# A change to a kernel

A Trainium2 kernel in Tile. Each change is traced through the code before it is run; then its result is given, and at the end why.

## The inputs

From the reference program:

~~~python
kernel_name = 'mk_hybrid_d2_jaxref_r8_1f246b'
~~~

The reference program's inputs, by name, type and shape:

~~~text
L0_attn_a_x: float32 [4, 1024, 128]
L0_attn_a_Wq: float32 [128, 1024]
L0_attn_a_Wk: float32 [128, 1024]
L0_attn_a_Wv: float32 [128, 1024]
L0_attn_a_Wo: float32 [1024, 128]
L0_attn_a_bo: float32 [128]
L0_attn_b_ln_w: float32 [128]
L0_attn_b_ln_b: float32 [128]
L0_attn_b_uv_w: float32 [640, 128]
L0_attn_b_uv_b: float32 [640]
L0_attn_b_gamma: float32 [2, 128]
L0_attn_b_beta: float32 [2, 128]
L0_attn_b_w: float32 [127]
L0_attn_b_o_w: float32 [128, 256]
L0_attn_b_o_b: float32 [128]
L0_ffn_Wr: float32 [128, 8]
L0_ffn_W1: float32 [8, 128, 512]
L0_ffn_b1: float32 [8, 512]
L0_ffn_W2: float32 [8, 512, 128]
L0_ffn_b2: float32 [8, 128]
L1_attn_a_ln_gamma: float32 [128]
L1_attn_a_ln_beta: float32 [128]
L1_attn_a_W_in: float32 [512, 128]
L1_attn_a_conv_w: float32 [256, 1, 4]
L1_attn_a_conv_b: float32 [256]
L1_attn_a_W_xproj: float32 [48, 256]
L1_attn_a_W_dt: float32 [256, 16]
L1_attn_a_b_dt: float32 [256]
L1_attn_a_A_log: float32 [256, 16]
L1_attn_a_D_param: float32 [256]
L1_attn_a_W_out: float32 [128, 256]
L1_attn_b_W_attn: float32 [128, 384]
L1_attn_b_b_attn: float32 [384]
L1_attn_b_W_proj: float32 [128, 128]
L1_attn_b_b_proj: float32 [128]
L1_ffn_w_gate: int32 [384, 128]
L1_ffn_w_up: int32 [384, 128]
L1_ffn_w_down: int32 [128, 384]
~~~

## The kernel

This version passes the check below. Parts that the changes do not touch are left out, as marked.

~~~python
import math
from contextlib import ExitStack
import numpy as np
import concourse.bass as bass
import concourse.tile as tile
from concourse import mybir
from concourse._compat import with_exitstack
from concourse.masks import make_identity
F32 = mybir.dt.float32
BF16 = mybir.dt.bfloat16
I32 = mybir.dt.int32
AF = mybir.ActivationFunctionType
ALU = mybir.AluOpType
AX = mybir.AxisListType
PSUM = bass.MemoryType.PSUM
DRAM = bass.MemoryType.DRAM
P = 128
B = 4
T = 1024
C = 128
NC = T // P
EPS = 1e-5
HEADS = 16
DH_A = 64
DH_B = 8
NEXP = 8
TOPK = 2
FF = 512
CAP = int(T / NEXP * 1.25)
# ... lines 30 to 33 left out
D_CONV = 4
DT_RANK = 16
HID = 384
MASKED = -3.0e38
SPAN = T - P
def _log1p():
    n = 10
    at = 0.5 + 0.5 * np.cos(np.pi * (np.arange(n) + 0.5) / n)
# ... lines 42 to 44 left out
class Kernel:
    def __init__(self, ctx: ExitStack, tc: tile.TileContext, ins: dict, out):
        self.tc, self.nc, self.ins, self.out = tc, tc.nc, ins, out
        nc = self.nc
        self.const = ctx.enter_context(tc.tile_pool(name="const", bufs=1))
        self.dram = ctx.enter_context(tc.tile_pool(name="dram", bufs=1, space=DRAM))
# ... lines 51 to 54 left out
        self.ident = self.const.tile([P, P], F32, name="ident")
# ... lines 56 to 59 left out
    def load(self, pool, name, shape=None, src=None, dtype=F32, engine=None):
        ap = self.ins[name] if src is None else src
        t = pool.tile(list(shape or ap.shape), dtype, name="w_" + name)
        (engine or self.nc.sync).dma_start(t, ap)
        return t
# ... lines 65 to 89 left out
    def transposed(self, psum, out, in_, weight=None, bias=None):
        nc = self.nc
        for h in range(2):
            pt = psum.tile([P, 512], F32, tag="pt", name="pt")
            for c in range(4):
                nc.tensor.transpose(pt[:, c * P : (c + 1) * P], in_[:, h * 4 + c, :], self.ident)
            dst = out[:, h * 512 : (h + 1) * 512]
            if weight is None:
                self.evacuate(dst, pt)
            else:
                nc.vector.tensor_scalar(dst, pt, weight, bias, ALU.mult, ALU.add)
    def order(self):
        last = []
        def pin(ins):
            if last:
                self.tc.add_manual_dep(
                    ins.ins, last[0].ins.name,
                    mybir.DependencyInfo(mybir.DependencyClass.NoSync, mybir.DependencyReason.DATA),
                    reason="order",
                )
            last[:] = [ins]
            return ins
        return pin
    def xb(self, b):
        return self.x[:, b * NC : (b + 1) * NC, :]
class AttentionA:
    Q = 2
    NQ = NC // 2
    NS = 3
# ... lines 119 to 128 left out
    def __call__(self):
        k, tc, nc = self.k, self.k.tc, self.k.nc
        wq, wk, wv, wo, bo = self.wq, self.wk, self.wv, self.wo, self.bo
        Q, NQ, NS, NP = self.Q, self.NQ, self.NS, HEADS // 2
        scale = 1.0 / math.sqrt(DH_A)
        with self.stack as ctx:
            one = ctx.enter_context(tc.tile_pool(name="a_one", bufs=1))
            sb = ctx.enter_context(tc.tile_pool(name="a_sb", bufs=2))
# ... lines 137 to 141 left out
            ident_b = one.tile([P, P], BF16, name="ident_b")
            make_identity(nc, ident_b)
            mask = one.tile([P, T], BF16, name="mask")
# ... lines 145 to 166 left out
                xl = one.tile([P, NC, C], F32, tag="xl", name="xl")
# ... lines 168 to 171 left out
                xts[b] = sb.tile([P, T], F32, tag="xt", name="xt")
# ... lines 173 to 188 left out
                def features(to, w, h):
                    half = slice(h * 512, (h + 1) * 512)
                    ps = ps_m.tile([P, 512], F32, tag="m", name="ps")
                    pe(nc.tensor.matmul(ps, w[:, cols], xts[b][:, half], start=True, stop=True))
                    if w is wq:
                        nc.scalar.mul(to[:, half], ps, scale)
                    else:
                        nc.vector.tensor_copy(to[:, half], ps)
                def values(h):
                    ps = ps_m.tile([P, 2, 2 * P], F32, tag="m", name="ps")
                    for c in range(2):
                        j = h * 2 + c
                        pe(nc.tensor.matmul(
                            ps[:, c, :], xts[b][:, j * P : (j + 1) * P], wv[:, g * P : (g + 2) * P],
                            start=True, stop=True,
                        ))
                    k.evacuate(both[:, h * 2 : h * 2 + 2, :], ps)
# ... lines 206 to 218 left out
                def product(h):
                    half = slice(h * 512, (h + 1) * 512)
                    ps = ps_m.tile([P, 512], F32, tag="m", name="ps")
                    pe(nc.tensor.matmul(ps, wo[:, g, :], ot[:, half], start=True, stop=True))
                    if g == 0:
                        nc.vector.tensor_copy(acc[:, half], ps)
                    else:
                        nc.vector.tensor_tensor(acc[:, half], ps, acc[:, half], ALU.add)
# ... lines 227 to 239 left out
                tops = sb.tile([P, 2, Q, 2], F32, tag="tops", name="tops", bufs=3)
# ... lines 241 to 271 left out
                        parts = sb.tile([P, NS, 2, Q], BF16, tag="parts", name="parts", bufs=4)
                        rest = sb.tile([P, 2, Q], F32, tag="rest", name="rest")
# ... lines 274 to 286 left out
            def ahead():
                while done[0] < done[1] + self.LEAD:
                    got = next(first, 0)
                    if got is None:
                        pieces.pop(0)[1]()
                    elif got:
                        done[0] += got
                    else:
                        break
            before, waiting = [], []
            def outputs(n, gq):
                p, parts = units.pop((n, gq))
                last = (gq + 1) * Q - 1
                for step in range(gq + 1):
                    products = []
                    for jb in (2 * step, 2 * step + 1):
# ... lines 303 to 309 left out
                        pt = sb.tile([P, 2, Q * P], F32, tag=f"pt{jb % 2}", name="pt")
# ... lines 311 to 321 left out
                    while waiting:
                        waiting.pop(0)()
# ... lines 324 to 329 left out
                    waiting.append(
# ... lines 331 to 337 left out
            def product(n, gq, o, products, last, at_end):
                for jb, lo, pt in products:
                    for h in range(2):
                        feats = slice(h * DH_A, (h + 1) * DH_A)
                        pe(nc.tensor.matmul(
                            o[feats, 0, lo:], pairs[n]["v"][:, jb, feats], pt[:, h, lo:],
                            start=jb == 0, stop=jb == last,
                        ))
                if at_end:
                    if gq == 0:
                        pairs[n]["o"] = sb.tile([P, T], F32, tag="ot", name="ot")
                    share = sb.tile([P, Q * P], F32, tag="share", name="share")
                    nc.scalar.copy(share, o[:, 1])
                    nc.vector.tensor_tensor(
                        pairs[n]["o"][:, gq * Q * P : (gq + 1) * Q * P], o[:, 0], share, ALU.mult
                    )
# ... lines 354 to 366 left out
            while waiting:
                while before:
                    before.pop(0)()
                waiting.pop(0)()
# ... lines 371 to 373 left out
class Mixture:
    def __init__(self, k: Kernel):
# ... lines 376 to 391 left out
        self.before = w.tile([P, P], F32, name="before")
        nc.gpsimd.memset(self.before, 1.0)
        nc.gpsimd.affine_select(
            out=self.before, in_=self.before, compare_op=ALU.is_gt, fill=0.0, base=0,
            pattern=[[1, P]], channel_multiplier=-1,
# ... lines 397 to 399 left out
    def __call__(self):
        k, tc, nc, ex = self.k, self.k.tc, self.k.nc, self
        NB = B * CAP
        with ExitStack() as ctx:
            one = ctx.enter_context(tc.tile_pool(name="m_one", bufs=1))
            sb = ctx.enter_context(tc.tile_pool(name="m_sb", bufs=2))
            dram = ctx.enter_context(tc.tile_pool(name="m_dram", bufs=1, space=DRAM))
            buf = one.tile([P, NEXP, B, CAP], F32, name="buf")
            rows = one.tile([P, B, NC, TOPK], I32, name="rows")
            share = one.tile([P, B, NC, TOPK], F32, name="share")
            y_rows = dram.tile([NEXP * NB, C], F32, name="y_rows")
            def route(b, xt, psum):
# ... lines 412 to 421 left out
                top = column("top8")
# ... lines 423 to 430 left out
                hot, prob, first = [], [], []
# ... lines 432 to 463 left out
                for n in range(TOPK):
                    mine = sb.tile(shape, F32, tag="mine", name="mine")
                    nc.vector.tensor_tensor(mine, hot[n], pos, ALU.mult)
                    at = column(f"at{n}")
# ... lines 468 to 499 left out
            with tc.tile_pool(name="m_psum", bufs=2, space=PSUM) as psum, tc.tile_pool(
                name="m_acc", bufs=1, space=PSUM
            ) as accs:
                for b in range(B):
                    xl = sb.tile([P, NC, C], F32, tag="xl", name="xl")
                    k.normalize(xl, k.xb(b))
                    xt = sb.tile([P, T], F32, tag="xt", name="xt")
                    k.transposed(psum, xt, xl)
                    dispatch(b, xl, route(b, xt, psum), accs)
            with tc.tile_pool(name="m_ph", bufs=4, space=PSUM) as ps_h, tc.tile_pool(
                name="m_py", bufs=4, space=PSUM
            ) as ps_y:
                half = NB // 2
                for e in range(NEXP):
                    src = buf[:, e, :, :].rearrange("p b s -> p (b s)")
                    hid = sb.tile([P, FF // P, NB], F32, tag="hid", name="hid")
                    for g in range(FF // P):
                        for h in range(2):
# ... lines 518 to 523 left out
                            bias = ex.b1[:, e * (FF // P) + g : e * (FF // P) + g + 1]
# ... lines 525 to 530 left out
                        ps = ps_y.tile([P, C], F32, tag="py", name="py")
# ... lines 532 to 540 left out
                for b in range(B):
                    for c in range(NC):
                        xc = k.x[:, b * NC + c, :]
                        for n in range(TOPK):
                            got = sb.tile([P, C], F32, tag="got", name="got", bufs=8)
# ... lines 546 to 552 left out
class GatedAttention:
    def __init__(self, k: Kernel):
        self.k, nc, w = k, k.nc, k.const
        self.bias = self.relative_bias()
# ... lines 557 to 563 left out
    def relative_bias(self):
# ... lines 565 to 568 left out
        with k.tc.tile_pool(name="rel", bufs=1) as pool:
            dram = k.dram.tile([P, pitch], F32, name="rel_rows")
# ... lines 571 to 578 left out
        bias = k.const.tile([P, T + SPAN], F32, name="rel_bias")
        nc.sync.dma_start(bias, bass.AP(dram.tensor, P - 1, [[pitch - 1, P], [1, T + SPAN]]))
        return bias
    def __call__(self):
        k, tc, nc = self.k, self.k.tc, self.k.nc
        uvw, uvb, uvb_v, ln, gb = self.uvw, self.uvb, self.uvb_v, self.ln, self.gb
        ow, ob, bias = self.ow, self.ob, self.bias
        with ExitStack() as ctx:
            one = ctx.enter_context(tc.tile_pool(name="g_one", bufs=1))
            cos, sin = k.load(one, "cosT"), k.load(one, "sinT")
            sb = ctx.enter_context(tc.tile_pool(name="g_sb", bufs=2))
            ps_t = ctx.enter_context(tc.tile_pool(name="g_pt", bufs=2, space=PSUM))
            ps_s = ctx.enter_context(tc.tile_pool(name="g_ps", bufs=2, space=PSUM))
# ... lines 592 to 594 left out
            scale = 1.0 / math.sqrt(128)
            def prepare(b):
                xl = sb.tile([P, NC, C], F32, tag="xl", name="xl")
# ... lines 598 to 604 left out
                xt = sb.tile([P, T], F32, tag="xt", name="xt")
                k.transposed(ps_t, xt, xn, ln[:, 0:1], ln[:, 1:2])
                ut = one.tile([P, NE, T], F32, tag="ut", name="ut")
                base = one.tile([P, T], F32, tag="base", name="base")
                for g in (0, 1, 4):
                    for h in range(2):
                        half = slice(h * 512, (h + 1) * 512)
                        ps = ps_t.tile([P, 512], F32, tag="pt", name="ps")
# ... lines 613 to 619 left out
                    ps = ps_t.tile([P, 2, E_GAU], F32, tag="pt", name="ps")
# ... lines 621 to 629 left out
                turned = []
# ... lines 631 to 642 left out
            def attend(b, ut, v, q, kk):
                gated = one.tile([P, NE, T], F32, tag="gated", name="gated")
                for h in range(2):
                    half = slice(h * 512, (h + 1) * 512)
                    acc = [ps_a.tile([P, 512], F32, tag=f"acc{e}", name="acc") for e in range(NE)]
                    waiting = None
                    def product(j, r, acc=acc):
                        for e in range(NE):
                            nc.tensor.matmul(
                                acc[e], v[:, j, e * P : (e + 1) * P], r, start=j == 0, stop=j == NC - 1
                            )
                    for j in range(NC):
                        ps = ps_s.tile([P, 512], F32, tag="s", name="ps")
                        nc.tensor.matmul(ps, kk[:, j * P : (j + 1) * P], q[:, half], start=True, stop=True)
                        r = sb.tile([P, 512], F32, tag="r", name="r", bufs=3)
                        y = h * 512 - j * P + SPAN
                        nc.vector.scalar_tensor_tensor(
                            r, ps, scale, bias[:, y : y + 512], ALU.mult, ALU.add
                        )
                        nc.scalar.activation(r, r, AF.Relu)
                        nc.scalar.activation(r, r, AF.Square)
                        if waiting is not None:
                            product(*waiting)
                        waiting = (j, r)
                    product(*waiting)
                    for e in range(NE):
                        nc.vector.tensor_tensor(gated[:, e, half], acc[e], ut[:, e, half], ALU.mult)
                for c in range(NC):
                    ps = ps_t.tile([P, 512], F32, tag="pt", name="ps")
                    for e in range(NE):
                        nc.tensor.matmul(
                            ps[:, :C], gated[:, e, c * P : (c + 1) * P], ow[:, e, :],
                            start=e == 0, stop=e == NE - 1,
                        )
                    xc = k.x[:, b * NC + c, :]
                    nc.vector.tensor_tensor(xc, ps[:, :C], xc, ALU.add)
            for b in range(B):
                attend(b, *prepare(b))
class StateSpace:
# ... lines 682 to 697 left out
    def with_taps(self, pool, psum):
        k, nc, NG = self.k, self.k.nc, self.NG
        out = pool.tile([P, D_CONV, D_INNER], F32, name="w_taps")
        for g in range(NG):
            cols = slice(g * P, (g + 1) * P)
            ps = psum.tile([P, T], F32, tag="pt", name="ps")
            nc.tensor.transpose(ps[:, :C], self.w_in[:, cols], k.ident)
            rows = pool.tile([P, D_CONV, C], F32, tag="tap_rows", name="tap_rows")
            for t in range(D_CONV):
                nc.vector.tensor_scalar(rows[:, t, :], ps[:, :C], self.per[:, g, t : t + 1], None, ALU.mult)
            ps = psum.tile([P, T], F32, tag="pt", name="ps")
# ... lines 709 to 714 left out
        e = tmp.tile([P, NC, C], F32, tag="xl", name="e").rearrange("p c d -> p (c d)")
        acc = tmp.tile([P, NC, C], F32, tag="xn", name="acc").rearrange("p c d -> p (c d)")
        nc.scalar.activation(e, ps, AF.Abs, bias=bias)
        nc.scalar.activation(out, ps, AF.Relu, bias=bias)
        nc.scalar.activation(e, e, AF.Exp, scale=-1.0)
# ... lines 720 to 726 left out
    def __call__(self):
        k, tc, nc, NG = self.k, self.k.tc, self.k.nc, self.NG
        per = self.per
        PAD = D_CONV - 1
        NPROJ = DT_RANK + 2 * D_STATE
        with ExitStack() as ctx:
            one = ctx.enter_context(tc.tile_pool(name="s_one", bufs=1))
            sb = ctx.enter_context(tc.tile_pool(name="s_sb", bufs=2))
            dram = ctx.enter_context(tc.tile_pool(name="s_dram", bufs=2, space=DRAM))
            ps_t = ctx.enter_context(tc.tile_pool(name="s_pt", bufs=1, space=PSUM))
            ps_h = ctx.enter_context(tc.tile_pool(name="s_ph", bufs=2, space=PSUM))
# ... lines 738 to 740 left out
            xt = one.tile([P, PAD + T], F32, name="xt")
            nc.gpsimd.memset(xt[:, :PAD], 0.0)
            ready = {}
            def prepare(b):
                xl = one.tile([P, NC, C], F32, tag="xl", name="xl")
# ... lines 746 to 751 left out
                ps = ps_t.tile([P, T], F32, tag="pt", name="ps")
# ... lines 753 to 761 left out
                    ps = ps_t.tile([P, T], F32, tag="pt", name="ps")
# ... lines 763 to 770 left out
                    ps = ps_t.tile([P, T], F32, tag="pt", name="ps")
# ... lines 772 to 779 left out
                ps = ps_t.tile([P, T], F32, tag="pt", name="ps")
                for half in HALVES:
                    for g in range(NG):
                        nc.tensor.matmul(
                            ps[:NPROJ, half], self.w_x[:, g, :], u[:, g, half], start=g == 0, stop=g == NG - 1
                        )
                nc.scalar.copy(proj, ps[:NPROJ, :])
                b_rows = dram.tile([D_STATE, T], F32, tag="b_rows", name="b_rows")
                nc.sync.dma_start(b_rows, proj[DT_RANK : DT_RANK + D_STATE, :])
                ps = ps_t.tile([P, NC, NPROJ], F32, tag="pt", name="ps")
                for c in range(NC):
                    nc.tensor.transpose(ps[:, c, :], proj[:, c * P : (c + 1) * P], k.ident[:NPROJ, :NPROJ])
                by_time = sb.tile([P, NC, D_STATE], F32, tag="by_time", name="by_time")
                nc.scalar.copy(by_time, ps[:, :, DT_RANK + D_STATE :])
# ... lines 794 to 796 left out
                yield
                for g in range(NG):
                    ps = ps_t.tile([P, T], F32, tag="pt", name="ps")
                    for half in HALVES:
                        nc.tensor.matmul(
                            ps[:, half], self.w_dt[:, g * P : (g + 1) * P], proj[:DT_RANK, half],
                            start=True, stop=True,
                        )
                    yield from self.softplus(delta[:, g, :], ps, per[:, g, D_CONV + 1 : D_CONV + 2], one)
                    nc.vector.tensor_tensor(du[:, g, :], delta[:, g, :], u[:, g, :], ALU.mult)
                    yield
            def scan(b, meanwhile):
                gate, u, b_rows, by_time, delta, du = ready.pop(b)
                acc = ps_y.tile([P, NC, D_INNER], F32, tag="y", name="acc")
                for n in range(D_STATE):
                    bs = sb.tile([P, T], F32, tag="bs", name="bs")
                    nc.sync.dma_start(bs, b_rows[n : n + 1, :].to_broadcast([P, T]))
                    states = []
                    for g in range(NG):
                        decay = sb.tile([P, T], F32, tag="decay", name="decay")
                        nc.scalar.activation(decay, delta[:, g, :], AF.Exp, scale=self.a[:, g, n : n + 1])
                        st = sb.tile([P, T], F32, tag="st", name="st", bufs=4)
                        nc.vector.tensor_tensor(st, du[:, g, :], bs, ALU.mult)
                        nc.vector.tensor_tensor_scan(st, decay, st, 0.0, ALU.mult, ALU.add)
                        states.append(st)
                    for c in range(0, NC, 2):
                        ps = ps_h.tile([P, 2, D_INNER], F32, tag="h", name="ps")
                        for m in range(2):
                            for g in range(NG):
                                nc.tensor.transpose(
                                    ps[:, m, g * P : (g + 1) * P], states[g][:, (c + m) * P : (c + m + 1) * P],
                                    k.ident,
# ... lines 829 to 832 left out
                        nc.tensor.matmul(
                            acc[:, c : c + 2, :].rearrange("p c d -> p (c d)"), k.ident,
                            hc.rearrange("p c d -> p (c d)"), start=n == 0, stop=n == D_STATE - 1,
                        )
                    next(meanwhile, None)
                for _ in meanwhile:
                    pass
                y_rows = one.tile([P, NC, D_INNER], F32, tag="y_rows", name="y_rows")
                for c in range(0, NC, 4):
                    nc.scalar.copy(y_rows[:, c : c + 4, :], acc[:, c : c + 4, :])
                for g in range(NG):
                    ps = ps_t.tile([P, T], F32, tag="pt", name="ps")
                    for c in range(NC):
                        nc.tensor.transpose(
                            ps[:, c * P : (c + 1) * P], y_rows[:, c, g * P : (g + 1) * P], k.ident
                        )
                    y = u[:, g, :]
                    nc.vector.scalar_tensor_tensor(
                        y, y, per[:, g, D_CONV + 2 : D_CONV + 3], ps, ALU.mult, ALU.add
                    )
                    nc.vector.tensor_tensor(y, y, gate[:, g, :], ALU.mult)
                ps = ps_t.tile([P, NC, C], F32, tag="pt", name="ps")
# ... lines 855 to 860 left out
                nc.vector.tensor_tensor(k.xb(b), ps, k.xb(b), ALU.add)
            for _ in prepare(0):
                pass
            for b in range(B):
                scan(b, prepare(b + 1) if b + 1 < B else iter(()))
class GatedFFN:
    def __init__(self, k: Kernel):
# ... lines 868 to 870 left out
        self.up = self.scaled("wuT", [P, HID], k.ins["wuT"])
        self.down = self.scaled("wdT", [P, NG, C], k.ins["wdT"].rearrange("(g p) c -> p g c", p=P))
    def scaled(self, name, shape, src):
        k = self.k
        with k.tc.tile_pool(name="int_" + name, bufs=1) as pool:
            whole = k.load(pool, name, shape, src, I32)
            t = k.const.tile(shape, F32, name="f_" + name)
            k.nc.vector.tensor_scalar(t, whole, float(np.float32(1.0 / 127.0)), None, ALU.mult)
        return t
    def __call__(self):
        k, tc, nc, NG = self.k, self.k.tc, self.k.nc, self.NG
        with ExitStack() as ctx:
            sb = ctx.enter_context(tc.tile_pool(name="f_sb", bufs=2))
            ps_t = ctx.enter_context(tc.tile_pool(name="f_pt", bufs=2, space=PSUM))
            ps_f = ctx.enter_context(tc.tile_pool(name="f_pf", bufs=2, space=PSUM))
            ps_o = ctx.enter_context(tc.tile_pool(name="f_po", bufs=2, space=PSUM))
            for b in range(B):
                xl = sb.tile([P, NC, C], F32, tag="xl", name="xl")
                k.normalize(xl, k.xb(b))
                xt = sb.tile([P, T], F32, tag="xt", name="xt")
                k.transposed(ps_t, xt, xl)
                for h in range(2):
                    half = slice(h * 512, (h + 1) * 512)
                    hid = sb.tile([P, NG, 512], F32, tag="hid", name="hid")
                    for g in range(NG):
                        cols = slice(g * P, (g + 1) * P)
                        pg = ps_f.tile([P, 512], F32, tag="gate", name="pg")
                        nc.tensor.matmul(pg, self.gate[:, cols], xt[:, half], start=True, stop=True)
                        pu = ps_f.tile([P, 512], F32, tag="up", name="pu")
                        nc.tensor.matmul(pu, self.up[:, cols], xt[:, half], start=True, stop=True)
                        nc.scalar.activation(hid[:, g, :], pg, AF.Silu)
                        nc.vector.tensor_tensor(hid[:, g, :], hid[:, g, :], pu, ALU.mult)
                    for c in range(4):
                        ps = ps_o.tile([P, C], F32, tag="o", name="ps")
                        for g in range(NG):
                            nc.tensor.matmul(
                                ps, hid[:, g, c * P : (c + 1) * P], self.down[:, g, :],
                                start=g == 0, stop=g == NG - 1,
                            )
                        xc = k.x[:, b * NC + h * 4 + c, :]
                        nc.vector.tensor_tensor(xc, ps, xc, ALU.add)
class AttentionB:
    G = 4
    NS = 3
    ROWS = NS * NS * DH_B
    FULL = ROWS + NS
    VW = 32
    NB = 3
    def __init__(self, k: Kernel):
        self.k, w = k, k.const
        self.wq_t = k.load(w, "WqbT")
        self.wk_t = k.load(w, "WkbT")
        self.wv = k.load(w, "Wvb")
        self.rot = k.load(w, "rot")
        self.b_qk = k.load(w, "bqk")
        self.b_v = k.broadcast_row(w, "bv", C)
        self.wp = k.load(w, "Wproj")
        self.bp = k.broadcast_row(w, "bproj", C)
    def __call__(self):
        k, tc, nc = self.k, self.k.tc, self.k.nc
        G, NS, ROWS, FULL, VW = self.G, self.NS, self.ROWS, self.FULL, self.VW
        NGR, NB, VS = HEADS // G, self.NB, DH_B + 1
        by_feature = "c (g a d) -> c g d a"
# ... lines 934 to 960 stand in the diff
                nc.vector.memset(k4[n][64:P], -1.0)
            vx = [one.tile([P, NC, HEADS * VS + VW - VS], F32, name=f"vx_{n}") for n in range(2)]
            for n in range(2):
                nc.gpsimd.memset(vx[n], 1.0)
            turned = []
            for n, src in enumerate((self.wq_t, self.wk_t)):
                ps = ps_t.tile([P, C], F32, tag="pt", name="ps")
                nc.tensor.matmul(ps, src, self.rot, start=True, stop=True)
                w = one.tile([P, C], F32, name=f"w_turned{n}")
                nc.vector.tensor_copy(
                    w.rearrange("c (g d a) -> c g d a", g=NGR, d=DH_B),
                    ps.rearrange(by_feature, g=NGR, d=DH_B),
                )
                turned.append(w)
            bias = one.tile([P, 2], F32, name="b_turned")
            ps = ps_t.tile([P, 2], F32, tag="pt", name="ps")
            rot = one.tile([P, C], F32, name="rot_by_feature")
            nc.vector.tensor_copy(
                rot.rearrange("c (g d a) -> c g d a", g=NGR, d=DH_B),
                self.rot.rearrange(by_feature, g=NGR, d=DH_B),
            )
# ... lines 982 to 1040 stand in the diff
            def maxima(at):
                qq, kk = q4[at % NB], k4[at % NB]
                for hq in range(2):
                    tops = sb.tile([P, 2, G, 4], F32, tag="tops", name="tops")
                    for n in range(4):
# ... lines 1046 to 1172 stand in the diff
LOADS = [AttentionA, GatedAttention, GatedFFN, StateSpace, AttentionB, Mixture]
@with_exitstack
def kernel_body(ctx: ExitStack, tc: tile.TileContext, ins: dict, out: bass.AP):
    k = Kernel(ctx, tc, ins, out)
    made = {layer: layer(k) for layer in LOADS if layer in LAYERS}
    for layer in LAYERS:
        made[layer]()
    for b in range(B):
        tc.nc.sync.dma_start(
            out[b * T : (b + 1) * T, :].rearrange("(c p) d -> p c d", p=P), k.xb(b)
        )
def rope_tables():
    half = C // 2
    freq = (10000.0 ** (np.arange(half) / half)).astype(np.float32)
    angle = (freq[:, None] * np.arange(T, dtype=np.float32)[None, :]).astype(np.float64)
    cos, sin = np.cos(angle).astype(np.float32), np.sin(angle).astype(np.float32)
    return np.concatenate([cos, cos]), np.concatenate([-sin, sin])
def head_rotation():
    theta = np.float32(1.0) / np.float32(10000.0) ** (np.arange(0, DH_B, 2, dtype=np.float32) / DH_B)
    angle = np.arange(HEADS, dtype=np.float32)[:, None] * theta[None, :]
    cos, sin = np.cos(angle).reshape(-1), np.sin(angle).reshape(-1)
    even, odd = np.arange(0, C, 2), np.arange(1, C, 2)
    rot = np.zeros((C, C), np.float32)
    rot[even, even], rot[odd, even] = cos, -sin
    rot[odd, odd], rot[even, odd] = cos, sin
    return rot
def laid_out(i: dict) -> dict:
    f = np.ascontiguousarray
    cos, sin = rope_tables()
    return {
        "x": f(i["L0_attn_a_x"].reshape(B * T, C)),
# ... lines 1204 to 1244 left out
        "heads": np.repeat(np.eye(HEADS, dtype=np.float32), DH_B, axis=0),
# ... lines 1246 to 1253 left out
def build(arrays):
# ... lines 1255 to 1260 left out
    out = nc.dram_tensor("out_0_dram", (B * T, C), F32, kind="ExternalOutput").ap()
# ... lines 1262 to 1264 left out
def kernel(**inputs):
# ... lines 1266 to 1269 left out
    return r.results[0]["out_0_dram"].reshape(B, T, C)
~~~

## The check

Each version is built for the chip and then run in the instruction-level simulator with its race detector on. The run must end, and the outputs must be finite and agree with the reference within bounds. A version can fail by a data race, a semaphore race, a deadlock, NaN or inf, wrong values, a read of memory that it has not written, or a refusal by the build. The simulator fills memory that was never written with NaN and refuses most reads of bytes that still belong to an earlier tile. Tile gives a tile its slot at its first write; tiles of one tag take their slots in the order in which the code first writes them, while other ready work may be reordered; a deadlock over slots is found when the kernel is built. The race detector takes semaphore waits and drains, with what follows from them, as order. Queue order serves between TensorE's matmuls and transposes, except in the row-tile case below; on another engine it does not order a compute instruction's write after an earlier compute instruction's read, whatever the distance. It also counts as data races, when nothing orders them, two engines on one PSUM bank and 32-partition quadrant, reads included; two matmuls from different row tiles of one tiling mode into one bank and quadrant; and two Pool instructions in which different Q7 cores both read or both write the same 16 partitions, the cores being counted from each operand's start partition. A wait on an engine's compute instruction covers its earlier compute instructions. Most reads of SBUF or PSUM bytes last written under another tensor's name are refused, padding included.

## Change 1, to the kernel above

~~~diff
--- before.py
+++ after.py
@@ -934,27 +934,29 @@
         with ExitStack() as ctx:
             one = ctx.enter_context(tc.tile_pool(name="b_one", bufs=1))
             sb = ctx.enter_context(tc.tile_pool(name="b_sb", bufs=2))
+            dram = ctx.enter_context(tc.tile_pool(name="b_dram", bufs=4, space=DRAM))
             ps_s = ctx.enter_context(tc.tile_pool(name="b_ps", bufs=2, space=PSUM))
             ps_x = ctx.enter_context(tc.tile_pool(name="b_px", bufs=2, space=PSUM))
-            pe = k.order()
             ps_o = ctx.enter_context(tc.tile_pool(name="b_po", bufs=1, space=PSUM))
             ps_t = ctx.enter_context(tc.tile_pool(name="b_pt", bufs=1, space=PSUM))
-            parts = [k.dram.tile([NGR, NS, DH_B, G, T], BF16, name=f"b_parts{m}") for m in range(2)]
+            pe = k.order()
+            parts = [
+                [k.dram.tile([NGR, NS, DH_B, G, T], BF16, name=f"b_parts{m}_{n}") for m in range(2)]
+                for n in range(2)
+            ]
             scale = 1.0 / math.sqrt(DH_B)
             ident_b = one.tile([P, P], BF16, name="ident_b")
             make_identity(nc, ident_b)
-            mask = one.tile([P, 512], BF16, name="mask")
-            nc.gpsimd.memset(mask, 0.0)
-            nc.gpsimd.affine_select(
-                out=mask[:, 512 - P :], in_=mask[:, 512 - P :], compare_op=ALU.is_ge, fill=MASKED, base=0,
-                pattern=[[-1, P]], channel_multiplier=1,
-            )
-            later = one.tile([P, P], BF16, name="later")
-            nc.gpsimd.memset(later, 0.0)
-            nc.gpsimd.affine_select(
-                out=later, in_=later, compare_op=ALU.is_ge, fill=MASKED, base=0, pattern=[[1, P]],
-                channel_multiplier=-1,
-            )
+            masks = []
+            for n, (step, up) in enumerate(((-1, 1), (1, -1))):
+                m = one.tile([P, P], BF16, name=f"mask{n}")
+                nc.gpsimd.memset(m, 0.0)
+                nc.gpsimd.affine_select(
+                    out=m, in_=m, compare_op=ALU.is_ge, fill=MASKED, base=0, pattern=[[step, P]],
+                    channel_multiplier=up,
+                )
+                masks.append(m)
+            by_query, by_key = masks
             q4 = [one.tile([P, G, T], BF16, name=f"q4_{n}") for n in range(NB)]
             k4 = [one.tile([P, G, T], BF16, name=f"k4_{n}") for n in range(NB)]
             for n in range(NB):
@@ -982,59 +984,71 @@
             nc.tensor.matmul(ps, rot, self.b_qk, start=True, stop=True)
             nc.vector.tensor_copy(bias, ps)
             outs = {}
+            pieces, later = [], []
             def prepare(b):
                 xl = one.tile([P, NC, C], F32, tag="xl", name="xl")
                 k.normalize(xl, k.xb(b))
-                xt = one.tile([P, T], F32, tag="xt", name="xt")
-                k.transposed(ps_t, xt, xl)
                 nc.gpsimd.tensor_tensor(
                     k.xb(b), k.xb(b), self.bp.unsqueeze(1).to_broadcast([P, NC, C]), ALU.add
                 )
-                for m, w in enumerate(turned):
-                    full = one.tile([P, T], F32, tag=f"full{m}", name="full")
+                xt = one.tile([P, T], F32, tag="xt", name="xt")
+                outs[b] = sb.tile([P, NC, C], F32, tag="o", name="o_all")
+                def across(h):
+                    ps = ps_t.tile([P, 512], F32, tag="pt", name="ps")
+                    for c in range(4):
+                        pe(nc.tensor.transpose(ps[:, c * P : (c + 1) * P], xl[:, h * 4 + c, :], k.ident))
+                    nc.scalar.copy(xt[:, h * 512 : (h + 1) * 512], ps)
+                def features(m, h, full):
+                    half = slice(h * 512, (h + 1) * 512)
+                    ps = ps_t.tile([P, 512], F32, tag="pt", name="ps")
+                    pe(nc.tensor.matmul(ps, turned[m], xt[:, half], start=True, stop=True))
+                    if m == 0:
+                        nc.vector.tensor_scalar(full[:, half], ps, bias[:, 0:1], scale, ALU.add, ALU.mult)
+                    else:
+                        nc.scalar.activation(full[:, half], ps, AF.Identity, bias=bias[:, 1:2])
+                    if h == 0:
+                        return
                     split = nc.gpsimd if m == 0 else nc.vector
-                    for h in range(2):
-                        half = slice(h * 512, (h + 1) * 512)
-                        ps = ps_t.tile([P, 512], F32, tag="pt", name="ps")
-                        nc.tensor.matmul(ps, w, xt[:, half], start=True, stop=True)
-                        if m == 0:
-                            nc.vector.tensor_scalar(full[:, half], ps, bias[:, 0:1], scale, ALU.add, ALU.mult)
-                        else:
-                            nc.scalar.activation(full[:, half], ps, AF.Identity, bias=bias[:, 1:2])
                     for i in range(NS):
                         part = sb.tile([P, T], BF16, tag=f"part{m}", name="part")
                         split.tensor_copy(part, full)
                         if i + 1 < NS:
                             split.tensor_tensor(full, full, part, ALU.subtract)
-                        nc.sync.dma_start(parts[m][:, i].rearrange("g d a t -> g (d a) t"), part)
-                for h in range(2):
+                        nc.sync.dma_start(parts[b % 2][m][:, i].rearrange("g d a t -> g (d a) t"), part)
+                def values(h):
                     ps = ps_t.tile([P, 4, C], F32, tag="pt", name="ps")
                     for c in range(4):
                         j = h * 4 + c
-                        nc.tensor.matmul(
+                        pe(nc.tensor.matmul(
                             ps[:, c, :], xt[:, j * P : (j + 1) * P], self.wv, start=True, stop=True
-                        )
+                        ))
                     for c in range(4):
+                        to = vx[b % 2][:, h * 4 + c, : HEADS * VS].rearrange("p (n d) -> p n d", d=VS)
                         nc.vector.tensor_tensor(
-                            vx[b % 2][:, h * 4 + c, : HEADS * VS].rearrange("p (n d) -> p n d", d=VS)[:, :, :DH_B],
-                            ps[:, c, :].rearrange("p (n d) -> p n d", d=DH_B),
+                            to[:, :, :DH_B], ps[:, c, :].rearrange("p (n d) -> p n d", d=DH_B),
                             self.b_v.rearrange("p (n d) -> p n d", d=DH_B), ALU.add,
                         )
-                outs[b] = sb.tile([P, NC, C], F32, tag="o", name="o_all")
+                pieces.extend([lambda: across(0), lambda: across(1)])
+                for m in (1, 0):
+                    full = one.tile([P, T], F32, tag=f"full{m}", name="full")
+                    pieces.extend(lambda h=h, m=m, full=full: features(m, h, full) for h in range(2))
+                pieces.extend([lambda: values(0), lambda: values(1)])
             def load(at):
                 b, g = units[at]
-                if g == 0:
-                    prepare(b)
+                q_parts, k_parts = parts[b % 2]
                 part = DH_B * G * T
                 nc.gpsimd.dma_start(
                     k4[at % NB][:ROWS],
-                    bass.AP(parts[1].tensor, parts[1].offset + g * NS * part, [[0, NS], [G * T, NS * DH_B], [1, G * T]]),
+                    bass.AP(
+                        k_parts.tensor, k_parts.offset + g * NS * part,
+                        [[0, NS], [G * T, NS * DH_B], [1, G * T]],
+                    ),
                 )
                 for i in range(NS):
                     nc.gpsimd.dma_start(
                         q4[at % NB][i * NS * DH_B : (i + 1) * NS * DH_B],
                         bass.AP(
-                            parts[0].tensor, parts[0].offset + (g * NS + i) * part,
+                            q_parts.tensor, q_parts.offset + (g * NS + i) * part,
                             [[0, NS], [G * T, DH_B], [1, G * T]],
                         ),
                     )
@@ -1046,127 +1060,157 @@
                         ib = hq * 4 + n
                         for half in range(hq + 1):
                             lo, hi = half * 512, min(half * 512 + 512, (ib + 1) * P)
-                            for a in range(G):
-                                s = ps_s.tile([P, 512], F32, tag="s", name="s")
-                                pe(nc.tensor.matmul(
-                                    s[:, : hi - lo], qq[:ROWS, a, ib * P : (ib + 1) * P], kk[:ROWS, a, lo:hi],
-                                    start=True, stop=True,
-                                ))
-                                top = tops[:, half, a, n : n + 1]
-                                if half < hq:
-                                    nc.vector.tensor_reduce(top, s, AX.X, ALU.max)
-                                else:
-                                    masked = sb.tile([P, 512], BF16, tag="masked", name="masked")
-                                    nc.vector.tensor_tensor_reduce(
-                                        masked[:, : hi - lo], s[:, : hi - lo], mask[:, 512 - hi + lo :], 1.0,
-                                        -3.4e38, ALU.add, ALU.max, top,
-                                    )
-                                yield (hi - lo) // P
-                    if hq:
-                        nc.vector.tensor_tensor(tops[:, 0], tops[:, 0], tops[:, 1], ALU.max)
-                    split = sb.tile([P, NS, G, 4], BF16, tag="split", name="split")
-                    rest = sb.tile([P, G, 4], F32, tag="rest", name="rest")
-                    nc.gpsimd.tensor_copy(split[:, 0], tops[:, 0])
-                    nc.gpsimd.tensor_tensor(rest, tops[:, 0], split[:, 0], ALU.subtract)
-                    nc.gpsimd.tensor_copy(split[:, 1], rest)
-                    nc.gpsimd.tensor_tensor(split[:, 2], rest, split[:, 1], ALU.subtract)
+                            for two in range(0, G, 2):
+                                s = ps_s.tile([P, 2, 512], F32, tag="s", name="s")
+                                for a in range(2):
+                                    pe(nc.tensor.matmul(
+                                        s[:, a, : hi - lo], qq[:ROWS, two + a, ib * P : (ib + 1) * P],
+                                        kk[:ROWS, two + a, lo:hi], start=True, stop=half < hq,
+                                    ))
+                                    if half == hq:
+                                        pe(nc.tensor.matmul(
+                                            s[:, a, hi - lo - P : hi - lo], ident_b, by_query,
+                                            start=False, stop=True,
+                                        ))
+                                nc.vector.tensor_reduce(
+                                    tops[:, half, two : two + 2, n], s[:, :, : hi - lo], AX.X, ALU.max
+                                )
+                                if n == 3 and half == hq and two + 2 == G:
+                                    subtracted(qq, tops, hq)
+                                yield 2 * (hi - lo) // P
+            def subtracted(qq, tops, hq):
+                if hq:
+                    nc.vector.tensor_tensor(tops[:, 0], tops[:, 0], tops[:, 1], ALU.max)
+                split = sb.tile([P, NS, G, 4], BF16, tag="split", name="split")
+                rest = sb.tile([P, G, 4], F32, tag="rest", name="rest")
+                nc.gpsimd.tensor_copy(split[:, 0], tops[:, 0])
+                nc.gpsimd.tensor_tensor(rest, tops[:, 0], split[:, 0], ALU.subtract)
+                nc.gpsimd.tensor_copy(split[:, 1], rest)
+                nc.gpsimd.tensor_tensor(split[:, 2], rest, split[:, 1], ALU.subtract)
+                def across():
                     ps = ps_t.tile([NS * G * 4, P], BF16, tag="pt", name="ps")
-                    nc.tensor.transpose(ps, split.rearrange("p s a n -> p (s a n)"), ident_b)
+                    pe(nc.tensor.transpose(ps, split.rearrange("p s a n -> p (s a n)"), ident_b))
                     rows = sb.tile([NS * G * 4, P], BF16, tag="rows", name="rows")
                     nc.vector.tensor_copy(rows, ps)
-                    for i in range(NS):
-                        for a in range(G):
-                            nc.sync.dma_start(
-                                qq[ROWS + i : ROWS + i + 1, a, hq * 512 : (hq + 1) * 512],
-                                rows[(i * G + a) * 4 : (i * G + a + 1) * 4],
-                            )
-            waiting = []
+                    there = dram.tile([NS * G * 4, P], BF16, tag="rows", name="rows_there")
+                    nc.sync.dma_start(there, rows)
+                    nc.sync.dma_start(
+                        qq[ROWS:FULL, :, hq * 512 : (hq + 1) * 512],
+                        there.rearrange("(s a n) t -> s a (n t)", s=NS, a=G),
+                    )
+                later.append(across)
+            waiting, stream, done = [], [], [0, 0]
+            def ahead(upto):
+                while stream and done[0] < upto:
+                    got = next(stream[0], None)
+                    if got is None:
+                        stream.pop(0)
+                    else:
+                        done[0] += got
             def attend(at):
                 b, g = units[at]
                 qq, kk = q4[at % NB], k4[at % NB]
+                def heads(p, jb, hq, lo, first):
+                    for a in range(first, first + 2):
+                        x = ps_x.tile([P, 512], F32, tag="x", name="x")
+                        pe(nc.tensor.matmul(
+                            x[:, lo:], kk[:FULL, a, jb * P : (jb + 1) * P],
+                            qq[:FULL, a, hq * 512 + lo : (hq + 1) * 512], start=True, stop=jb < hq * 4,
+                        ))
+                        if jb >= hq * 4:
+                            pe(nc.tensor.matmul(x[:, lo : lo + P], ident_b, by_key, start=False, stop=True))
+                        nc.scalar.activation(p[:, a, lo:], x[:, lo:], AF.Exp)
                 for hq in range(2):
-                    o = ps_o.tile([P, 512], F32, tag="o", name="o")
                     last = hq * 4 + 3
+                    o = None
                     for jb in range(last + 1):
+                        pieces[:0], later[:] = later, []
                         lo = max(0, jb * P - hq * 512)
+                        w = (512 - lo) // P
                         p = sb.tile([P, G, 512], F32, tag="p", name="p")
-                        for two in range(0, G, 2):
-                            x = ps_x.tile([P, 2, 512], F32, tag="x", name="x")
-                            for a in range(2):
-                                pe(nc.tensor.matmul(
-                                    x[:, a, lo:], kk[:FULL, two + a, jb * P : (jb + 1) * P],
-                                    qq[:FULL, two + a, hq * 512 + lo : (hq + 1) * 512],
-                                    start=True, stop=jb < hq * 4,
-                                ))
-                                if jb >= hq * 4:
-                                    pe(nc.tensor.matmul(
-                                        x[:, a, lo : lo + P], ident_b, later, start=False, stop=True
-                                    ))
-                            nc.scalar.activation(p[:, two : two + 2, lo:], x[:, :, lo:], AF.Exp)
-                            yield (512 - lo) // P
+                        heads(p, jb, hq, lo, 0)
+                        ahead(done[1] + 2 * w)
                         while waiting:
                             waiting.pop()()
-                            yield (512 - lo) // P * 2
+                        if o is None:
+                            o = ps_o.tile([P, 512], F32, tag="o", name="o")
+                        heads(p, jb, hq, lo, 2)
+                        if pieces:
+                            pieces.pop(0)()
+                        done[1] += 4 * w
+                        ahead(done[1])
                         waiting.append(
-                            lambda b=b, g=g, hq=hq, o=o, jb=jb, last=last, lo=lo, p=p: values(b, g, hq, o, jb, last, lo, p)
+                            lambda hq=hq, o=o, jb=jb, last=last, lo=lo, p=p: values(b, g, hq, o, jb, last, lo, p)
                         )
             def values(b, g, hq, o, jb, last, lo, p):
                 for a in range(G):
+                    first = (g * G + a) * VS
                     pe(nc.tensor.matmul(
-                        o[a * VW : (a + 1) * VW, lo:], vx[b % 2][:, jb, (g * G + a) * VS : (g * G + a) * VS + VW], p[:, a, lo:],
+                        o[a * VW : (a + 1) * VW, lo:], vx[b % 2][:, jb, first : first + VW], p[:, a, lo:],
                         start=jb == 0, stop=jb == last,
                     ))
                 if jb < last:
                     return
                 turned_o = sb.tile([P, 512], F32, tag="turned_o", name="turned_o")
                 nc.scalar.copy(turned_o, o)
-                ps = ps_t.tile([P, 4, G, VW], F32, tag="pt", name="ps")
-                for c in range(4):
-                    nc.tensor.transpose(
-                        ps[:, c].rearrange("p a v -> p (a v)"), turned_o[:, c * P : (c + 1) * P], k.ident
+                def across():
+                    ps = ps_t.tile([P, 4, G, VW], F32, tag="pt", name="ps")
+                    for c in range(4):
+                        pe(nc.tensor.transpose(
+                            ps[:, c].rearrange("p a v -> p (a v)"), turned_o[:, c * P : (c + 1) * P], k.ident
+                        ))
+                    r = sb.tile([P, 4, G], F32, tag="r", name="r")
+                    nc.vector.reciprocal(r, ps[:, :, :, DH_B])
+                    feats = slice(g * G * DH_B, (g + 1) * G * DH_B)
+                    nc.vector.tensor_tensor(
+                        outs[b][:, hq * 4 : hq * 4 + 4, feats].rearrange("p c (a d) -> p c a d", d=DH_B),
+                        ps[:, :, :, :DH_B], r.unsqueeze(3).to_broadcast([P, 4, G, DH_B]), ALU.mult,
                     )
-                r = sb.tile([P, 4, G], F32, tag="r", name="r")
-                nc.vector.reciprocal(r, ps[:, :, :, DH_B])
-                feats = slice(g * G * DH_B, (g + 1) * G * DH_B)
-                nc.vector.tensor_tensor(
-                    outs[b][:, hq * 4 : hq * 4 + 4, feats].rearrange("p c (a d) -> p c a d", d=DH_B),
-                    ps[:, :, :, :DH_B], r.unsqueeze(3).to_broadcast([P, 4, G, DH_B]), ALU.mult,
-                )
-                if g == NGR - 1 and hq == 1:
-                    finish(b)
+                    if g == NGR - 1 and hq == 1:
+                        finish(b)
+                later.append(across)
             def finish(b):
-                ot = one.tile([P, T], F32, tag="xt", name="ot")
-                k.transposed(ps_t, ot, outs.pop(b))
-                for h in range(2):
+                ot = one.tile([P, T], F32, tag="ot", name="ot")
+                o_all = outs.pop(b)
+                def across(h):
+                    ps = ps_t.tile([P, 512], F32, tag="pt", name="ps")
+                    for c in range(4):
+                        pe(nc.tensor.transpose(ps[:, c * P : (c + 1) * P], o_all[:, h * 4 + c, :], k.ident))
+                    nc.scalar.copy(ot[:, h * 512 : (h + 1) * 512], ps)
+                def product(h):
                     ps = ps_t.tile([P, 4, C], F32, tag="pt", name="ps")
                     for c in range(4):
                         at = (h * 4 + c) * P
-                        nc.tensor.matmul(ps[:, c, :], ot[:, at : at + P], self.wp, start=True, stop=True)
+                        pe(nc.tensor.matmul(ps[:, c, :], ot[:, at : at + P], self.wp, start=True, stop=True))
                     xc = k.x[:, b * NC + h * 4 : b * NC + h * 4 + 4, :]
                     nc.vector.tensor_tensor(xc, ps, xc, ALU.add)
+                pieces.extend([lambda: across(0), lambda: across(1), lambda: product(0), lambda: product(1)])
+            def rest():
+                while pieces or later:
+                    pieces[:0], later[:] = later, []
+                    pieces.pop(0)()
             units = [(b, g) for b in range(B) for g in range(NGR)]
-            load(0)
-            load(1)
-            load(2)
-            for _ in maxima(0):
-                pass
-            for at in range(len(units)):
-                streams = [attend(at)]
+            prepare(0)
+            rest()
+            for at in range(NB):
+                load(at)
+            stream.append(maxima(0))
+            ahead(4 * 36)
+            done[:] = [0, 0]
+            rest()
+            for at, (b, g) in enumerate(units):
+                if g == 0 and b + 1 < B:
+                    prepare(b + 1)
                 if at + 1 < len(units):
-                    streams.append(maxima(at + 1))
-                done = [0] * len(streams)
-                live = list(range(len(streams)))
-                while live:
-                    n = min(live, key=lambda n: done[n])
-                    got = next(streams[n], None)
-                    if got is None:
-                        live.remove(n)
-                    else:
-                        done[n] += got
+                    stream.append(maxima(at + 1))
+                attend(at)
+                ahead(1 << 30)
+                done[:] = [0, 0]
                 if at + NB < len(units):
                     load(at + NB)
             while waiting:
                 waiting.pop()()
+            rest()
 LAYERS = [
     AttentionA, Mixture, GatedAttention, Mixture, StateSpace, GatedFFN, AttentionB, GatedFFN,
 ]
~~~

### Trace

**1. The diff in order.**
- Pools: adds `b_dram` (bufs=4). `pe = k.order()` moves. `parts` becomes two DRAM pairs.
- Masks: `mask` and `later` tiles become two [P,P] tiles, `by_query` and `by_key`. The name `later` becomes a list.
- `prepare`: its TensorE work is split into closures on `pieces`, all pinned with `pe`.
- `load`: reads `parts[b % 2]` and no longer calls `prepare`.
- `maxima`: `s` becomes [P,2,512]. A mask matmul and one two-head `tensor_reduce` replace the per-head work. `subtracted` puts its transpose on `later`, with a bounce through DRAM `there`.
- `attend`: no longer a generator. `x` becomes [P,512], and `heads`, `ahead` and `pieces` interleave.
- `values`, `finish`, `rest` and the driver loop are changed.

**2. PSUM budget.** `s` is 4096 B per partition, 2 banks, times bufs 2 = 4. `x` is 1 bank times 2 = 2. `o` is 1 and `pt` is 1. The total is 8 of 8. Before it was 2+4+1+1 = 8, so this fits. `s[:, 0]` and `s[:, 1]` each fill one bank, so no matmul crosses a bank.

**3. SBUF growth.** `ot` adds 4 KiB. `masked` frees 2 KiB and the masks free 768 B. The growth is about 1.25 KiB, and the total cannot be formed from the printed lines. No new large tag appears.

**4. Masks.** `by_query` uses step -1 and multiplier 1: it keeps p - j >= 0, partition being query and column key. `by_key` uses 1 and -1: it keeps query >= key. Both match the removed tiles. `ident_b.T @ mask` reproduces the mask: 0 times -3e38 is a zero, and -3e38 is finite in bf16. Does the mask matmul add or overwrite? The first matmul, `start=True`, covers `: hi - lo`, which includes the last P columns. The Trainium skill's PSUM page says a matmul without `first_mm` accumulates where the bit is set, and nothing pinned comes between. It adds. Both matmuls have K of 72 or 128 from partition 0, so no smaller row tiles are involved.

**5. Reduce.** `tops[:, half, two : two + 2, n]` is [P,2], the input is [P,2,W], and the reduction over X gives [P,2]. Only written columns `: hi - lo` are read. For hq=0 only `tops[:, 0]` is used. For hq=1 both halves are written before `subtracted`, which runs at n=3, half=1, two=2. This is complete.

**6. The stabilising rows: are they traced before `attend(at+1)` reads `qq[:FULL]`?** Its first `heads` runs before any `pieces.pop`, so `across` must already have run in unit `at`.
- Work in attend: w is 4,3,2,1 for hq=0 and 4,4,4,4,4,3,2,1 for hq=1, so done[1] ends at 4·36 = 144.
- Maxima yields: ib0 gives 2,2; ib1 4,4; ib2 6,6; ib3 8,8 (total 40). The final ib7 takes done[0] through 112, 120, 128, 136, 144.
- hq=0: after jb1, `ahead(28)` reaches 32. At jb2, `ahead(32)` does nothing and then `ahead(36)` runs the last ib3 step, which calls `subtracted`. At jb3, `pieces[:0], later[:] = later, []` puts it at the front and it is popped.
- hq=1: done[1] is 120 after jb4, 132 after jb5 and 140 after jb6. At jb6 `ahead(132 + 4)` stops at 136, and `ahead(140)` runs the last step and appends to `later`. At jb7 it moves to the front and `pieces.pop(0)()` runs it.

The question closes: both rows are written one iteration before the unit ends. The margin is exactly one trip.

**7. The start.** `ahead(4 * 36)` stops at 144 with the generator suspended after its last yield, both `subtracted` calls made. Two `split` tiles are pending against bufs=2. `rest()` runs both. `maxima(0)` later returns None and is removed without counting, so unit 0 keeps step 6's counts.

**8. Piece supply for the next batch.** In unit (b,0) `prepare(b+1)` adds 8 pieces. For b>=1:
- hq=0: jb0 takes a piece, jb1 the previous `turned_o` transpose (which calls `finish(b-1)`, adding 4 at the back), jb2 a piece, jb3 the subtraction.
- hq=1: jb0 takes a piece, jb1 the `turned_o` transpose, jb2 to jb6 five pieces, jb7 the subtraction.

All 8 prepare pieces run in (b,0). `load(at + NB)` first needs batch b+1 after (b,1), so its parts are written. The four finish pieces run in (b,1). At the end `rest()` loops over `pieces or later`, so `finish(3)` and its extension also run.

**9. Buffers across batches.**
- `parts[(b+1)%2]` is rewritten in (b,0). The last load of batch b-1 was issued after (b-1,0).
- `vx[(b+1)%2]`: its last reader, `values` of (b-1,3), jb7, runs at (b,0), jb0 from `waiting`, before the values pieces.
- `outs`: three tiles can exist by name, with bufs=2. `outs[b+1]` is first written in (b+1,0), while `outs[b-1]` is last read in (b,1). The slot comes at the first write, so it is free.
- `xt`, `xl` and `full` have all reads done in the unit of their writes. `ot` now has its own tag, so it cannot block `xt`.

**10. Slots inside attend.** `p` of jb+1 is written by `heads(..., 0)` while `p` of jb waits. `p` of jb-1 was consumed in trip jb, so two slots suffice. `o`: the old tile is finished by `values` and `nc.scalar.copy(turned_o, o)` before `waiting` is empty, and the new `o` is first written one trip later. `pt` has one slot, but each piece allocates, writes and evacuates inside itself. Every pinned TensorE instruction depends only on earlier traced ones, so no slot cycle forms.

**11. The DRAM bounce.** `there` is [48,P], row order (s a n). The view `s a (n t)` is [3,4,512] and matches `qq[ROWS:FULL, :, hq * 512 : ...]`; row s goes to partition 72+s and the query is n·128+t. Partitions come from dim 0, as required. `there` is written by one DMA and read by the next. The DMA page says the same queue does not order them, but both go through a tracked tile, so a completion wait is placed.

**12. Closures and names.** `h`, `m` and `full` are bound as defaults. `values` and `across` in `prepare` are local there, and `attend` sees the outer `values`. `rest` in `subtracted` is a local tile. In `attend`, `b, g` belong to that call. None leaks.

**13. Residual access.** `load(at+3)` overwrites `q4[at%3]` after every `heads` of unit `at` is traced, and no pending piece names that tile, because the `across` pieces for unit at+1 have run by step 6. In `prepare`, the Pool add of `self.bp` on `k.xb(b)` follows `normalize`, and `product` adds later in the same tracked tile.

**14. Weighing.** No fault was found. The riskiest access is the read of `qq[72:75]` at the head of `attend(at+1)`, closed by `ahead(done[1])` at 140 followed by `pieces.pop(0)()` at jb7. Next is the full PSUM, at exactly 8 banks. The forecast is a pass.

Verdict before the run: it passes the check (chance of passing: 86 in 100).

### Result

The version passed the check. It also gave the right result on a Trainium2 chip.

## Why change 1 passed

A near version read memory that it had not written, or went out of bounds:

~~~text
RuntimeError: Attempt to read data for sbuf tensor q4_1_20660 (id: 2975) accessed memory that's potentially conflicting with
  - xt_20406 (line 890, id: 2961)
~~~

From that version to this one:

~~~diff
--- before.py
+++ after.py
@@ -941,5 +941,8 @@
             ps_t = ctx.enter_context(tc.tile_pool(name="b_pt", bufs=1, space=PSUM))
             pe = k.order()
-            parts = [k.dram.tile([NGR, NS, DH_B, G, T], BF16, name=f"b_parts{m}") for m in range(2)]
+            parts = [
+                [k.dram.tile([NGR, NS, DH_B, G, T], BF16, name=f"b_parts{m}_{n}") for m in range(2)]
+                for n in range(2)
+            ]
             scale = 1.0 / math.sqrt(DH_B)
             ident_b = one.tile([P, P], BF16, name="ident_b")
@@ -1012,5 +1015,5 @@
                         if i + 1 < NS:
                             split.tensor_tensor(full, full, part, ALU.subtract)
-                        nc.sync.dma_start(parts[m][:, i].rearrange("g d a t -> g (d a) t"), part)
+                        nc.sync.dma_start(parts[b % 2][m][:, i].rearrange("g d a t -> g (d a) t"), part)
                 def values(h):
                     ps = ps_t.tile([P, 4, C], F32, tag="pt", name="ps")
@@ -1032,9 +1035,13 @@
                 pieces.extend([lambda: values(0), lambda: values(1)])
             def load(at):
-                g = units[at][1]
+                b, g = units[at]
+                q_parts, k_parts = parts[b % 2]
                 part = DH_B * G * T
                 nc.gpsimd.dma_start(
                     k4[at % NB][:ROWS],
-                    bass.AP(parts[1].tensor, parts[1].offset + g * NS * part, [[0, NS], [G * T, NS * DH_B], [1, G * T]]),
+                    bass.AP(
+                        k_parts.tensor, k_parts.offset + g * NS * part,
+                        [[0, NS], [G * T, NS * DH_B], [1, G * T]],
+                    ),
                 )
                 for i in range(NS):
@@ -1042,5 +1049,5 @@
                         q4[at % NB][i * NS * DH_B : (i + 1) * NS * DH_B],
                         bass.AP(
-                            parts[0].tensor, parts[0].offset + (g * NS + i) * part,
+                            q_parts.tensor, q_parts.offset + (g * NS + i) * part,
                             [[0, NS], [G * T, DH_B], [1, G * T]],
                         ),
@@ -1098,5 +1105,5 @@
                     got = next(stream[0], None)
                     if got is None:
-                        stream.pop()
+                        stream.pop(0)
                     else:
                         done[0] += got
~~~

The place most easily broken is the supply of rows `qq[ROWS:FULL]`, partitions 72 to 74, which `attend` reads through `qq[:FULL, ...]`. `load` fills only the first 72; the rest come from `maxima` through `subtracted`.

At the start `ahead(4 * 36)` stops with `done[0]` at 144. `maxima(0)` is suspended after its last yield and still sits in `stream`. Unit 0 appends `maxima(1)` behind it. The next `next(stream[0], None)` returns None, and `stream.pop(0)` discards the exhausted generator. `maxima(1)` then runs, and its second `across` is popped in the last trip of unit 0.

The near version has `stream.pop()`, which discards the live `maxima(1)`; the next call removes `maxima(0)`. Nothing writes those rows of `q4[1]` before `attend(1)` reads them. The message names `q4_1` and an earlier `xt`, as expected. It names no instruction, but the `x` matmuls in `heads` are the only reads of `q4` beyond row 71 (`maxima` reads `qq[:ROWS]`), so the read is that of unit 1. The doubled `parts` in the same diff are a separate repair: with one pair, `prepare(1)` would overwrite batch 0's parts during unit 0, before `load(3)` reads them. That would give wrong values, not this message. The deciding facts come from the code (which list entry goes) and from the check's rule on bytes still held by an earlier tile.

The trace in hindsight. The forecast was right. Steps 6 and 7 decided it: the counts 36, 132, 140 and 144 recount correctly, and step 7 saw that `maxima(0)` "later returns None and is removed". It never quoted `stream.pop(0)`, the line that makes this safe.

Step 6 is false in "both rows are written one iteration before the unit ends. The margin is exactly one trip": the first set is written at hq=0, jb=3, the second at hq=1, jb=7, the last trip, so no trip is spare.

Step 13 gives a wrong reason, "because the `across` pieces for unit at+1 have run": the tile is that of unit at, whose pieces ran before `attend(at)`.

Step 4 is inexact in "Both matmuls have K of 72 or 128": the `x` matmul reads `:FULL`, so its K is 75. That is still more than 64 rows from partition 0, so the conclusion stands.

The pass settles the 8-bank fit and the SBUF total left open in step 3.

To carry over. When generators that are only partly drained are queued in a list, step the hand-over from one to the next and check that the entry removed is the exhausted one, then confirm that the rows the next one writes exist before their first read.
